# Macaron block: routed expert feed-forward, multi-head attention, second routed feed-forward

A Trainium2 kernel in raw Bass, and a series of changes to it. Each change is traced through the code, then its result is given.

Three loops of `B` = 4 trips run `ffn_stage(0, b)`, `mha_stage(b)` and `ffn_stage(1, b)`, each trip updating one block of the resident tensor `xs`; the sync queue stores a block after its second feed-forward. The tensor queue writes eight PSUM banks, the scalar and vector queues drain them, and gpsimd folds `vt` into `vv` and adds `acc` into `xs`. The feed-forward buffers, the attention buffers and the set-up buffers are three groups opened and closed one after another, so they share SBUF bytes. Everything is ordered by hand-counted semaphores. `x_ffn` and `x_mha` each start with one increment, so a value of n + 1 means that n stages have finished.

## The inputs

The reference program's inputs, by name, type and shape:

~~~text
L0_attn_x: float32 [4, 512, 128]
L0_attn_W_qkv: float32 [384, 128]
L0_attn_b_qkv: float32 [384]
L0_attn_W_out: float32 [128, 128]
L0_attn_b_out: float32 [128]
L0_ffn_q_w: float32 [1024, 128]
L0_ffn_k_w: float32 [1024, 128]
L0_ffn_v_w: float32 [64, 128, 128]
L0_ffn_o_w: float32 [64, 128, 128]
L0_ffn_sel_v_w: float32 [64, 128]
L0_ffn_sel_o_w: float32 [64, 128]
L0_ffn_route_scale: float32 [1]
~~~

## The kernel

This version passes the check below.

~~~python
from contextlib import ExitStack
import numpy as np
import concourse.bass as bass
from concourse import mybir
F32 = mybir.dt.float32
F32R = mybir.dt.float32r
ALU = mybir.AluOpType
ACT = mybir.ActivationFunctionType
AX = mybir.AxisListType
B, S, D = 4, 512, 128
P = 128
QT = S // P
H, E = 8, 8
HE = H * E
G = 4
NH, DH = 16, 8
NG, GH = 4, 4
R = 32
LN_EPS = 1e-5
FFN_SCALE = 1.0 / float(np.sqrt(P))
MHA_SCALE = 1.0 / float(np.sqrt(DH))
UNITS = H * QT
MU = NG * QT * GH
class Chain:
    def __init__(self, eng, sem):
        self.eng, self.sem, self.done, self.base = eng, sem, 0, 0
    def then(self, ins):
        ins.then_inc(self.sem, 1)
        self.done += 1
        return ins
    def settle(self):
        self.eng.wait_ge(self.sem, self.base + self.done)
    def link(self, ins):
        self.then(ins)
        self.settle()
    def enter(self, i, per):
        self.before, self.per = self.done + 0, per
        self.base, self.done = i * per + self.before, 0
    def leave(self, trips):
        assert self.done == self.per, (self.done, self.per)
        self.base, self.done = 0, self.before + trips * self.per
def macaron_kernel(nc, x, W_qkv, b_qkv, W_out, b_out, q_w, k_w, v_w, o_w, sel_v_w, sel_o_w, route_scale, out):
    ctx = ExitStack()
    with ctx:
        def sb(name, shape, dt=F32, at=ctx):
            return at.enter_context(nc.sbuf_tensor(name, shape, dt))
        def sem(name):
            return ctx.enter_context(nc.semaphore(name))
        xs = sb("xs", [P, B * QT, D])
        wv = sb("wv", [P, 2, HE, P], F32R)
        wo = sb("wo", [P, 2, HE, D], F32R)
        mh = sb("mh", [P, 2, H, D], F32R)
        ident = sb("ident", [P, P])
        selT = sb("selT", [D, 2 * HE])
        wqs = sb("wqs", [D, NG, P])
        wks = sb("wks", [D, NG, P])
        wvT = sb("wvT", [D, NH * DH])
        woT = sb("woT", [NH * DH, D])
        bvb = sb("bvb", [P, NH * DH])
        bout = sb("bout", [1, D])
        bst = sb("bst", [P, 2 * NG + 2])
        ones = sb("ones", [1, P])
        thr = sb("thr", [P, E])
        rsb = sb("rsb", [P, 2 * H])
        ph = sb("ph", [P, QT])
        eps = sb("eps", [P, QT])
        xn = sb("xn", [P, QT, D])
        cnt = sb("cnt", [P, QT * 2 * H, E])
        cmp_ = sb("cmp", [P, QT * 2 * H, E])
        gsum = sb("gsum", [P, QT * 2 * H])
        st = sb("st", [P, QT, 6])
        mv = sb("mv", [P, QT, 2])
        tick = sb("tick", [P, 1])
        ptick = sb("ptick", [P, 1])
        ve = sb("ve", [P, QT])
        rstd = sb("rstd", [P, QT])
        xT = sb("xT", [D, S])
        xhl = sb("xhl", [D, 2, S], F32R)
        gate = sb("gate", [P, QT, 2 * HE])
        gn = sb("gn", [P, 2, QT, E])
        nmin = sb("nmin", [P, 2, QT])
        den = sb("den", [P, 2, QT])
        rden = sb("rden", [P, 2, QT])
        base = ExitStack()
        with base:
            qhl = sb("qhl", [D, 2, S], F32R, base)
            chl = sb("chl", [P, 2, S], F32R, base)
            vv = sb("vv", [P, 2, QT, P], F32, base)
            pt = sb("pt", [P, QT, S], F32, base)
            pp = sb("pp", [P, 2, S], F32, base)
            vt = sb("vt", [P, 2, G * P], F32, base)
            ot = sb("ot", [P, 2, G * D], F32, base)
            acc = sb("acc", [P, QT, G * D], F32, base)
        base = ExitStack()
        with base:
            qk = sb("qk", [P, 2, 2, S], F32R, base)
            vext = sb("vext", [P, QT, NH, R], F32, base)
            pm = sb("pm", [P, GH, S], F32, base)
            ptm = sb("ptm", [P, GH, QT, P], F32, base)
            qkf = sb("qkf", [P, 2, S], F32, base)
            oT = sb("oT", [P, S], F32, base)
            oN = sb("oN", [P, QT, NH, DH], F32, base)
            mmax = sb("mmax", [P, GH], F32, base)
            mrd = sb("mrd", [P, QT, GH], F32, base)
        base = ExitStack()
        with base:
            raw = sb("raw", [P, 4, E, P], F32, base)
            qraw = sb("qraw", [P, H, D], F32, base)
            kraw = sb("kraw", [P, H, D], F32, base)
            wraw = sb("wraw", [P, 3, D], F32, base)
            woraw = sb("woraw", [P, D], F32, base)
            selraw = sb("selraw", [P, D], F32, base)
            braw = sb("braw", [1, 3 * D], F32, base)
            rsraw = sb("rsraw", [1, 1], F32, base)
            brow = sb("brow", [1, 2 * NG + 2, P], F32, base)
            bvrow = sb("bvrow", [1, NH * DH], F32, base)
            mf = sb("mf", [P, H, D], F32, base)
        bank = [ctx.enter_context(nc.psum_tensor(f"bank{i}", [P, 512], F32)) for i in range(8)]
        gb = bank[0:4]
        sbk = bank[4:6]
        tb = bank[6]
        qc = bank[7]
        names = """x_first x_rest small_in raw_free ones_set ident_set pool_own dve_own act_own
            tr_small mh_mm mh_scaled setup_rows rows_mm sel_ready act_setup
            mv_ready rstd_ready xn_ready xt_mm xt_ready lg_mm lg_exp prep_done
            q_mm q_hi q_lo s_mm s_min s_exp t_mm pt_act pt_dve av_mm c_hi c_lo gn_ready
            v0_mm v1_mm o0_mm o1_mm v_act v_dve o_act o_dve v_fold o_acc x_ffn
            mv_mm vext_ready qk_mm qkf_ready qk_ready ms_mm m_max m_exp mt_mm mpt_act mpt_dve
            mav_mm ot_ready ott_mm on_ready ont_mm ont_ready proj_mm x_mha stored""".split()
        s = {n: sem(n) for n in names}
        class Sems: pass
        Z = Sems()
        Z.__dict__.update(s)
        experts_in = [sem(f"experts_in{i}") for i in range(4)]
        x_v = x.rearrange("b (t p) d -> p (b t) d", p=P)
        out_v = out.rearrange("b (t p) d -> p (b t) d", p=P)
        wv_v = v_w.rearrange("n d p -> d n p")
        wo_v = o_w.rearrange("n p d -> p n d")
        SMALL = 9 * 16
        block = ctx.enter_context(nc.Block())
        @block.sync
        def _(sp):
            sp.dma_start(xs[:, 0:QT, :], x_v[:, 0:QT, :]).then_inc(Z.x_first, 16)
            sp.dma_start(selraw[0:HE, :], sel_v_w).then_inc(Z.small_in, 16)
            sp.dma_start(selraw[HE:2 * HE, :], sel_o_w).then_inc(Z.small_in, 16)
            sp.dma_start(qraw[:], q_w.rearrange("(h p) d -> p h d", p=P)).then_inc(Z.small_in, 16)
            sp.dma_start(kraw[:], k_w.rearrange("(h p) d -> p h d", p=P)).then_inc(Z.small_in, 16)
            sp.dma_start(wraw[:], W_qkv.rearrange("(t p) d -> p t d", p=P)).then_inc(Z.small_in, 16)
            sp.dma_start(woraw[:], W_out).then_inc(Z.small_in, 16)
            sp.dma_start(braw[:], b_qkv.rearrange("(a n) -> a n", a=1)).then_inc(Z.small_in, 16)
            sp.dma_start(bout[:], b_out.rearrange("(a n) -> a n", a=1)).then_inc(Z.small_in, 16)
            sp.dma_start(rsraw[:], route_scale.rearrange("(a n) -> a n", a=1)).then_inc(Z.small_in, 16)
            for n in range(2 * H):
                if n >= 4:
                    sp.wait_ge(Z.raw_free, n - 3)
                src = (wv_v, wo_v)[n % 2][:, (n // 2) * E:(n // 2 + 1) * E, :]
                sp.dma_start(raw[:, n % 4], src).then_inc(experts_in[n % 4], 16)
            sp.dma_start(xs[:, QT:, :], x_v[:, QT:, :]).then_inc(Z.x_rest, 16)
            with sp.Fori(0, B) as b:
                sp.wait_ge(Z.x_ffn, b + (B + 2))
                sp.dma_start(out_v[:, bass.ts(b, QT), :], xs[:, bass.ts(b, QT), :]).then_inc(Z.stored, 16)
            sp.wait_ge(Z.stored, 16 * B)
        @block.tensor
        def _(pe):
            mm, tr = nc.tensor.matmul, nc.tensor.transpose
            def split3(o, hi, lo, rhi, rlo):
                mm(o, hi, rhi, start=True, stop=False)
                mm(o, hi, rlo, start=False, stop=False)
                return mm(o, lo, rhi, start=False, stop=True)
            def prep_transpose(n, free):
                pe.wait_ge(Z.xn_ready, n + 1)
                free()
                for k in range(QT):
                    last = tr(qc[:, k * P:(k + 1) * P], xn[:, k, :], ident[:])
                last.then_inc(Z.xt_mm, 1)
            def prep_logits(n):
                pe.wait_ge(Z.xt_ready, n + 1)
                for k in range(QT):
                    last = mm(qc[:, k * P:(k + 1) * P], xT[:, k * P:(k + 1) * P], selT[:], start=True, stop=True)
                last.then_inc(Z.lg_mm, 1)
            pe.wait_ge(Z.small_in, SMALL)
            pe.wait_ge(Z.ident_set, 1)
            tr(bank[0][:, 0:P], selraw[:], ident[:])
            tr(bank[0][:, P:2 * P], woraw[:], ident[:]).then_inc(Z.tr_small, 1)
            for t in range(3):
                last = tr(bank[1][:, t * P:(t + 1) * P], wraw[:, t, :], ident[:])
            last.then_inc(Z.tr_small, 1)
            for h in range(H):
                last = mm(bank[2 + h // 4][:, (h % 4) * P:(h % 4 + 1) * P], qraw[:, h, :], kraw[:, h, :],
                          start=True, stop=True)
            last.then_inc(Z.mh_mm, 1)
            pe.wait_ge(Z.ones_set, 1)
            pe.wait_ge(Z.setup_rows, 1)
            for c in range(2 * NG + 2):
                mm(bank[4][:, c:c + 1], brow[0:1, c, :], ones[0:1, 0:1], start=True, stop=True)
            mm(bank[5][:, 0:NH * DH], ones[0:1, :], bvrow[0:1, :], start=True, stop=True)
            mm(bank[5][:, P:P + 1], ones[0:1, :], rsraw[0:1, :], start=True, stop=True).then_inc(Z.rows_mm, 1)
            prep_transpose(0, lambda: None)
            pe.wait_ge(Z.sel_ready, 1)
            prep_logits(0)
            def ffn_stage(f, b):
                n = 4 * f + b
                t = 8 * f + b
                q, s_, u = 8 * n, UNITS * n, UNITS * n
                def query(h):
                    pe.wait_ge(Z.c_lo, q + h - 1) if h >= 2 else None
                    split3(qc[:], mh[:, 0, h, :], mh[:, 1, h, :], xhl[:, 0, :], xhl[:, 1, :]).then_inc(Z.q_mm, 1)
                def score(h, k):
                    i = QT * h + k
                    if k == 0:
                        pe.wait_ge(Z.q_lo, q + h + 1)
                    if i >= 2:
                        pe.wait_ge(Z.s_exp, s_ + i - 1)
                    c = slice(k * P, (k + 1) * P)
                    split3(sbk[i % 2][:], qhl[:, 0, c], qhl[:, 1, c], xhl[:, 0, :], xhl[:, 1, :]).then_inc(Z.s_mm, 1)
                def values(h, k):
                    i = QT * h + k
                    c = slice(k * P, (k + 1) * P)
                    for half, (done, free) in enumerate(((Z.v0_mm, Z.v_act), (Z.v1_mm, Z.v_dve))):
                        if i >= 1:
                            pe.wait_ge(free, u + i)
                        e = slice(h * E + half * G, h * E + (half + 1) * G)
                        split3(gb[half][:], xhl[:, 0, c], xhl[:, 1, c], wv[:, 0, e, :], wv[:, 1, e, :]).then_inc(done, 1)
                def transposes(h, k):
                    i = QT * h + k
                    pe.wait_ge(Z.s_exp, s_ + i + 1)
                    if i >= 1:
                        pe.wait_ge((Z.pt_act, Z.pt_dve)[(i - 1) % 2], 16 * n + (i - 1) // 2 + 1)
                    for c in range(QT):
                        last = tr(tb[:, c * P:(c + 1) * P], pp[:, i % 2, c * P:(c + 1) * P], ident[:])
                    last.then_inc(Z.t_mm, 1)
                def context(h):
                    pe.wait_ge(Z.pt_act, 16 * n + 2 * h + 2)
                    pe.wait_ge(Z.pt_dve, 16 * n + 2 * h + 2)
                    pe.wait_ge(Z.v_fold, u + QT * (h + 1))
                    if h < H - 1:
                        pe.wait_ge(Z.q_lo, q + h + 2)
                    for c in range(QT):
                        last = mm(qc[:], vv[:, h % 2, c, :], pt[:, c, :], start=(c == 0), stop=(c == QT - 1))
                    last.then_inc(Z.av_mm, 1)
                def outputs(h, k):
                    i = QT * h + k
                    c = slice(k * P, (k + 1) * P)
                    if k == 0:
                        pe.wait_ge(Z.c_lo, q + h + 1)
                    if i == 0:
                        pe.wait_ge(Z.x_ffn, n + 1)
                    for half, (done, free) in enumerate(((Z.o0_mm, Z.o_act), (Z.o1_mm, Z.o_dve))):
                        if i >= 1:
                            pe.wait_ge(free, u + i)
                        e = slice(h * E + half * G, h * E + (half + 1) * G)
                        split3(gb[2 + half][:], chl[:, 0, c], chl[:, 1, c], wo[:, 0, e, :], wo[:, 1, e, :]).then_inc(done, 1)
                pe.wait_ge(Z.prep_done, t + 1)
                if f == 1:
                    pe.wait_ge(Z.x_mha, B + 1)
                query(0)
                for k in range(QT):
                    values(0, k)
                for h in range(H):
                    for k in range(QT):
                        score(h, k)
                        if h < H - 1:
                            if k == QT - 1:
                                query(h + 1)
                            values(h + 1, k)
                        if k >= 1:
                            transposes(h, k - 1)
                        if h >= 1:
                            outputs(h - 1, k)
                        if (h, k) == (3, 0):
                            prep_transpose(t + 1, lambda: pe.wait_ge(Z.c_lo, q + 3))
                        if (h, k) == (3, 2):
                            prep_logits(t + 1)
                            pe.wait_ge(Z.lg_exp, t + 2)
                    transposes(h, QT - 1)
                    context(h)
                for k in range(QT):
                    outputs(H - 1, k)
            def mha_stage(b):
                t = B + b
                m = MU * b
                def stack(g):
                    for c, w in enumerate((wqs, wks)):
                        n = 2 * g + c
                        if n >= 1:
                            pe.wait_ge(Z.qkf_ready, 2 * NG * b + n)
                        mm(qc[:], w[:, g, :], xT[:], start=True, stop=True).then_inc(Z.qk_mm, 1)
                def score(i):
                    g, k, j = i // (QT * GH), i // GH % QT, i % GH
                    if i % (QT * GH) == 0:
                        pe.wait_ge(Z.qk_ready, 2 * NG * b + 2 * g + 2)
                    if i >= GH:
                        pe.wait_ge(Z.m_exp, m + i - GH + 1)
                    r = slice(R * j, R * j + R)
                    mm(bank[j][:], qk[r, g % 2, 0, k * P:(k + 1) * P], qk[r, g % 2, 1, :],
                       start=True, stop=True).then_inc(Z.ms_mm, 1)
                def transposes(i):
                    pe.wait_ge(Z.m_exp, m + i + 1)
                    if i >= 2:
                        pe.wait_ge((Z.mpt_act, Z.mpt_dve)[i % 2], MU // 2 * b + i // 2)
                    for c in range(QT):
                        last = tr(sbk[i % 2][:, c * P:(c + 1) * P], pm[:, i % GH, c * P:(c + 1) * P], ident[:])
                    last.then_inc(Z.mt_mm, 1)
                def context(g, k):
                    a = QT * g + k
                    pe.wait_ge(Z.mpt_act, MU // 2 * b + GH // 2 * (a + 1))
                    pe.wait_ge(Z.mpt_dve, MU // 2 * b + GH // 2 * (a + 1))
                    if k == 0 and g == 0:
                        pe.wait_ge(Z.vext_ready, b + 1)
                    if k == 0 and g >= 1:
                        pe.wait_ge(Z.ot_ready, NG * b + g)
                    for c in range(QT):
                        for j in range(GH):
                            last = mm(tb[R * j:R * j + R, k * P:(k + 1) * P], vext[:, c, GH * g + j, :],
                                      ptm[:, j, c, :], start=(c == 0), stop=(c == QT - 1), skip_group_check=True)
                    last.then_inc(Z.mav_mm, 1)
                def out_transposes(g):
                    pe.wait_ge(Z.ot_ready, NG * b + g + 1)
                    if g < NG - 1:
                        pe.wait_ge(Z.qkf_ready, 2 * NG * b + 2 * min(g + 2, NG))
                    for k in range(QT):
                        last = tr(qc[:, k * P:(k + 1) * P], oT[:, k * P:(k + 1) * P], ident[:])
                    last.then_inc(Z.ott_mm, 1)
                pe.wait_ge(Z.xt_ready, t + 1)
                pe.wait_ge(Z.lg_exp, t + 1)
                pe.wait_ge(Z.prep_done, t + 1)
                pe.wait_ge(Z.x_ffn, B + 1)
                pe.wait_ge(Z.x_mha, b + 1)
                for k in range(QT):
                    last = mm(qc[:, k * P:(k + 1) * P], xT[:, k * P:(k + 1) * P], wvT[:], start=True, stop=True)
                last.then_inc(Z.mv_mm, 1)
                pe.wait_ge(Z.vext_ready, b + 1)
                stack(0)
                LEAD = 3
                for i in range(LEAD):
                    score(i)
                for i in range(MU):
                    g, u = i // (QT * GH), i % (QT * GH)
                    if i + LEAD < MU:
                        score(i + LEAD)
                    transposes(i)
                    if i % GH == 0 and i >= GH:
                        a = i // GH - 1
                        context(a // QT, a % QT)
                    if g >= 1 and u == 3:
                        out_transposes(g - 1)
                    if g < NG - 1 and u == 6:
                        if g >= 1:
                            pe.wait_ge(Z.on_ready, NG * b + g)
                        stack(g + 1)
                    if g == NG - 1 and u == 6:
                        prep_transpose(t + 1, lambda: pe.wait_ge(Z.on_ready, NG * b + NG - 1))
                    if g == NG - 1 and u == 9:
                        prep_logits(t + 1)
                context(NG - 1, QT - 1)
                pe.wait_ge(Z.lg_exp, t + 2)
                out_transposes(NG - 1)
                pe.wait_ge(Z.on_ready, NG * b + NG)
                for k in range(QT):
                    last = tr(sbk[0][:, k * P:(k + 1) * P], oN[:, k, :, :].rearrange("p h d -> p (h d)"), ident[:])
                last.then_inc(Z.ont_mm, 1)
                pe.wait_ge(Z.ont_ready, b + 1)
                for k in range(QT):
                    o = sbk[1][:, k * P:(k + 1) * P]
                    mm(o, oT[:, k * P:(k + 1) * P], woT[:], start=True, stop=False)
                    last = mm(o, ones[0:1, :], bout[0:1, :], start=False, stop=True)
                last.then_inc(Z.proj_mm, 1)
            with pe.Fori(0, B) as b:
                ffn_stage(0, b)
            with pe.Fori(0, B) as b:
                mha_stage(b)
            with pe.Fori(0, B) as b:
                ffn_stage(1, b)
        @block.scalar
        def _(act):
            activation = nc.scalar.activation
            def prep(n):
                act.wait_ge(Z.xt_mm, n + 1)
                activation(xT[:], qc[:], ACT.Copy).then_inc(Z.xt_ready, 1)
            def prep_exp(n):
                act.wait_ge(Z.lg_mm, n + 1)
                activation(xn[:].rearrange("p t d -> p (t d)"), qc[:], ACT.Exp, scale=-1.0).then_inc(Z.lg_exp, 1)
            act.wait_ge(Z.mh_mm, 1)
            for h in range(2):
                last = activation(mf[:, 4 * h:4 * h + 4, :].rearrange("p h d -> p (h d)"), bank[2 + h][:], ACT.Copy,
                                  scale=-FFN_SCALE)
            last.then_inc(Z.mh_scaled, 1)
            prep(0)
            prep_exp(0)
            for n in range(2 * H):
                act.wait_ge(experts_in[n % 4], 16 * (n // 4 + 1))
                w = (wv, wo)[n % 2]
                h = n // 2
                activation(w[:, 0, h * E:(h + 1) * E, :], raw[:, n % 4], ACT.Copy).then_inc(Z.act_setup, 1)
            def ffn_stage(f, b):
                n = 4 * f + b
                t = 8 * f + b
                q, u = 8 * n, UNITS * n
                def query(h):
                    act.wait_ge(Z.q_mm, q + h + 1)
                    activation(qhl[:, 0, :], qc[:], ACT.Copy).then_inc(Z.q_hi, 1)
                def context(h):
                    act.wait_ge(Z.av_mm, q + h + 1)
                    activation(chl[:, 0, :], qc[:], ACT.Copy).then_inc(Z.c_hi, 1)
                def values(h, k):
                    i = QT * h + k
                    act.wait_ge(Z.v0_mm, u + i + 1)
                    if i >= 2:
                        act.wait_ge(Z.v_fold, u + i - 1)
                    for e in range(G):
                        last = activation(vt[:, i % 2, e * P:(e + 1) * P], gb[0][:, e * P:(e + 1) * P], ACT.Copy,
                                          scale=gate[:, k, h * E + e:h * E + e + 1])
                    last.then_inc(Z.v_act, 1)
                def softmax(h, k):
                    i = QT * h + k
                    act.wait_ge(Z.s_min, u + i + 1)
                    if i >= 2:
                        act.wait_ge(Z.t_mm, u + i - 1)
                    activation(pp[:, i % 2, :], sbk[i % 2][:], ACT.Exp, bias=nmin[:, h % 2, k:k + 1], scale=-1.0,
                               accum_out=den[:, h % 2, k:k + 1]).then_inc(Z.s_exp, 1)
                def copy_pt(h, k):
                    i = QT * h + k
                    act.wait_ge(Z.t_mm, u + i + 1)
                    if k == 0 and h >= 1:
                        act.wait_ge(Z.av_mm, q + h)
                    activation(pt[:, :, k * P:(k + 1) * P], tb[:].rearrange("p (c q) -> p c q", c=QT),
                               ACT.Copy).then_inc(Z.pt_act, 1)
                def outputs(h, k):
                    i = QT * h + k
                    act.wait_ge(Z.o0_mm, u + i + 1)
                    if k == 0:
                        act.wait_ge(Z.gn_ready, q + h + 1)
                    if h >= 1 and i - QT >= 2:
                        act.wait_ge(Z.o_acc, (UNITS - QT) * n + i - QT - 1)
                    o = acc[:, k, :] if h == 0 else ot[:, i % 2, :]
                    for e in range(G):
                        last = activation(o[:, e * D:(e + 1) * D], gb[2][:, e * D:(e + 1) * D], ACT.Copy,
                                          scale=gn[:, h % 2, k, e:e + 1])
                    last.then_inc(Z.o_act, 1)
                act.wait_ge(Z.prep_done, t + 1)
                act.wait_ge(Z.x_ffn, n + 1)
                if f == 1:
                    act.wait_ge(Z.x_mha, B + 1)
                query(0)
                for k in range(QT):
                    values(0, k)
                for h in range(H):
                    for k in range(QT):
                        softmax(h, k)
                        if h < H - 1:
                            if k == QT - 1:
                                query(h + 1)
                            values(h + 1, k)
                        if k % 2 == 1:
                            copy_pt(h, k - 1)
                        if h >= 1:
                            outputs(h - 1, k)
                        if (h, k) == (3, 0):
                            prep(t + 1)
                        if (h, k) == (3, 2):
                            prep_exp(t + 1)
                    context(h)
                for k in range(QT):
                    outputs(H - 1, k)
            def mha_stage(b):
                t = B + b
                m = MU * b
                def stack(g):
                    for c in range(2):
                        n = 2 * g + c
                        act.wait_ge(Z.qk_mm, 2 * NG * b + n + 1)
                        if n >= 2:
                            act.wait_ge(Z.qk_ready, 2 * NG * b + n - 1)
                        activation(qkf[:, c, :], qc[:], ACT.Identity,
                                   bias=bst[:, c * NG + g:c * NG + g + 1]).then_inc(Z.qkf_ready, 1)
                def softmax(i):
                    act.wait_ge(Z.m_max, m + i + 1)
                    if i >= GH:
                        act.wait_ge(Z.mt_mm, m + i - GH + 1)
                    activation(pm[:, i % GH, :], bank[i % GH][:], ACT.Exp,
                               bias=mmax[:, i % GH:i % GH + 1], scale=-1.0).then_inc(Z.m_exp, 1)
                def copy_pt(i):
                    act.wait_ge(Z.mt_mm, m + i + 1)
                    if i >= GH:
                        act.wait_ge(Z.mav_mm, QT * NG * b + i // GH)
                    activation(ptm[:, i % GH, :, :].rearrange("p c q -> p (c q)"), sbk[i % 2][:],
                               ACT.Copy).then_inc(Z.mpt_act, 1)
                def copy_out(g):
                    act.wait_ge(Z.mav_mm, QT * NG * b + QT * (g + 1))
                    if g >= 1:
                        act.wait_ge(Z.ott_mm, NG * b + g)
                    activation(oT[:], tb[:], ACT.Copy).then_inc(Z.ot_ready, 1)
                act.wait_ge(Z.x_ffn, B + 1)
                act.wait_ge(Z.x_mha, b + 1)
                stack(0)
                for i in range(MU):
                    g, u = i // (QT * GH), i % (QT * GH)
                    softmax(i)
                    if i % 2 == 1:
                        copy_pt(i - 1)
                    if g >= 1 and u == 1:
                        copy_out(g - 1)
                    if g < NG - 1 and u == 7:
                        stack(g + 1)
                    if g == NG - 1 and u == 7:
                        prep(t + 1)
                    if g == NG - 1 and u == 10:
                        prep_exp(t + 1)
                copy_out(NG - 1)
                act.wait_ge(Z.ont_mm, b + 1)
                activation(oT[:], sbk[0][:], ACT.Copy).then_inc(Z.ont_ready, 1)
            with act.Fori(0, B) as b:
                ffn_stage(0, b)
            with act.Fori(0, B) as b:
                mha_stage(b)
            with act.Fori(0, B) as b:
                ffn_stage(1, b)
        @block.vector
        def _(dve):
            v = nc.vector
            own = Chain(dve, Z.dve_own)
            PREP = 12 + 3 * (E - 1)
            FFN_OWN = PREP + H
            MHA_OWN = PREP + 3 * NG
            def normalise(n, nb):
                for k in range(QT):
                    last = v.bn_stats(st[:, k, :], xs[:, nb * QT + k, :])
                own.link(last)
                v.memset(tick[:], 0.0)
                for k in range(QT):
                    last = v.bn_aggr(mv[:, k, :], st[:, k, :])
                last.then_inc(Z.mv_ready, 1)
                dve.wait_ge(Z.rstd_ready, n + 1)
                for k in range(QT):
                    last = v.tensor_scalar(xn[:, k, :], xs[:, nb * QT + k, :], mv[:, k, 0:1], rstd[:, k:k + 1],
                                           ALU.subtract, ALU.mult)
                last.then_inc(Z.xn_ready, 1)
            def gates(n):
                pr = xn[:].rearrange("p t (g e) -> p (t g) e", e=E)
                dve.wait_ge(Z.lg_exp, n + 1)
                own.link(v.memset(cnt[:], 0.0))
                own.link(v.tensor_scalar_add(pr, pr, 1.0))
                own.link(v.reciprocal(pr, pr))
                for k in range(1, E):
                    own.link(v.tensor_tensor(cmp_[:, :, 0:E - k], pr[:, :, 0:E - k], pr[:, :, k:E], ALU.is_ge))
                    own.link(v.tensor_tensor(cnt[:, :, k:E], cnt[:, :, k:E], cmp_[:, :, 0:E - k], ALU.add))
                    own.link(v.tensor_tensor(cnt[:, :, 0:E - k], cnt[:, :, 0:E - k], cmp_[:, :, 0:E - k], ALU.subtract))
                M = QT * 2 * H
                own.link(v.tensor_tensor(cmp_[:], cnt[:], thr[:].unsqueeze(1).to_broadcast([P, M, E]), ALU.is_lt))
                own.link(v.tensor_tensor(pr, pr, cmp_[:], ALU.mult))
                own.link(v.tensor_reduce(gsum[:], pr, AX.X, ALU.add))
                own.link(v.tensor_scalar_max(gsum[:], gsum[:], 1e-9))
                own.link(v.reciprocal(gsum[:], gsum[:]))
                own.link(v.tensor_tensor(gsum[:].rearrange("p (t g) -> p t g", t=QT),
                                         gsum[:].rearrange("p (t g) -> p t g", t=QT),
                                         rsb[:].unsqueeze(1).to_broadcast([P, QT, 2 * H]), ALU.mult))
                own.link(v.tensor_tensor(pr, pr,
                                         gsum[:].unsqueeze(2).to_broadcast([P, M, E]), ALU.mult))
            def commit(free):
                free()
                v.tensor_copy(gate[:].rearrange("p t d -> p (t d)"), xn[:].rearrange("p t d -> p (t d)"))
                own.link(v.tensor_copy(xhl[:, 0, :], xT[:]))
                v.tensor_tensor(xhl[:, 1, :], xT[:], xhl[:, 0, :].bitcast(F32), ALU.subtract).then_inc(Z.prep_done, 1)
            v.memset(ones[:], 1.0)
            v.memset(ph[:], -0.5)
            v.memset(eps[:], LN_EPS)
            v.memset(wqs[:], 0.0)
            v.memset(wks[:], 0.0)
            for e in range(E):
                v.memset(thr[:, e:e + 1], float(e - (E - 3)))
            own.link(v.memset(brow[:], 0.0))
            v.tensor_copy(ones[:], ones[:]).then_inc(Z.ones_set, 1)
            v.memset(gsum[:], 0.0).then_inc(Z.x_mha, 1)
            dve.wait_ge(Z.x_first, 16)
            normalise(0, 0)
            dve.wait_ge(Z.small_in, SMALL)
            heads = braw[:].rearrange("p (h c) -> p h c", h=NH)
            for r in range(3):
                c = slice(DH * r, DH * r + DH)
                v.tensor_scalar_mul(brow[0:1, 0:NG, :].rearrange("p g (j r) -> p (g j) r", j=GH)[:, :, c],
                                    heads[:, :, 0:DH], -MHA_SCALE)
                v.tensor_copy(brow[0:1, NG:2 * NG, :].rearrange("p g (j r) -> p (g j) r", j=GH)[:, :, c],
                              heads[:, :, DH:2 * DH])
            v.memset(brow[0:1, 2 * NG, :].rearrange("p (j r) -> p j r", j=GH)[:, :, 2 * DH:3 * DH], -1.0)
            v.memset(brow[0:1, 2 * NG + 1, :].rearrange("p (j r) -> p j r", j=GH)[:, :, DH:2 * DH], -1.0)
            v.tensor_copy(bvrow[:].rearrange("p (h c) -> p h c", h=NH), heads[:, :, 2 * DH:3 * DH]).then_inc(Z.setup_rows, 1)
            dve.wait_ge(Z.tr_small, 2)
            v.tensor_copy(selT[:], bank[0][:, 0:P]).then_inc(Z.sel_ready, 1)
            v.tensor_copy(woT[:], bank[0][:, P:2 * P])
            wh = bank[1][:, 0:3 * P].rearrange("p (h c) -> p h c", h=NH)
            for r in range(3):
                c = slice(DH * r, DH * r + DH)
                v.tensor_scalar_mul(wqs[:].rearrange("p g (j r) -> p (g j) r", j=GH)[:, :, c], wh[:, :, 0:DH], -MHA_SCALE)
                v.tensor_copy(wks[:].rearrange("p g (j r) -> p (g j) r", j=GH)[:, :, c], wh[:, :, DH:2 * DH])
            v.tensor_copy(wvT[:].rearrange("p (h c) -> p h c", h=NH), wh[:, :, 2 * DH:3 * DH])
            dve.wait_ge(Z.rows_mm, 1)
            v.tensor_copy(bst[:], bank[4][:, 0:2 * NG + 2])
            v.tensor_copy(bvb[:], bank[5][:, 0:NH * DH])
            v.tensor_copy(rsb[:, 0:H], bank[5][:, P:P + 1].to_broadcast([P, H]))
            own.link(v.tensor_scalar_mul(rsb[:, H:2 * H], bank[5][:, P:P + 1].to_broadcast([P, H]), 0.5))
            dve.wait_ge(Z.mh_scaled, 1)
            own.link(v.tensor_copy(mh[:, 0, :, :], mf[:]))
            v.tensor_tensor(mh[:, 1, :, :], mf[:], mh[:, 0, :, :].bitcast(F32), ALU.subtract)
            gates(0)
            for n in range(2 * H):
                w = (wv, wo)[n % 2]
                h = n // 2
                dve.wait_ge(Z.act_setup, n + 1)
                v.tensor_tensor(w[:, 1, h * E:(h + 1) * E, :], raw[:, n % 4],
                                w[:, 0, h * E:(h + 1) * E, :].bitcast(F32), ALU.subtract).then_inc(Z.raw_free, 1)
            commit(lambda: None)
            dve.wait_ge(Z.x_rest, 16)
            def ffn_stage(f, b):
                n = 4 * f + b
                t = 8 * f + b
                q, u = 8 * n, UNITS * n
                nb = (b + 1) % B
                def query(h):
                    dve.wait_ge(Z.q_hi, q + h + 1)
                    v.tensor_tensor(qhl[:, 1, :], qc[:], qhl[:, 0, :].bitcast(F32), ALU.subtract).then_inc(Z.q_lo, 1)
                def context(h):
                    dve.wait_ge(Z.c_hi, q + h + 1)
                    v.tensor_tensor(chl[:, 1, :], qc[:], chl[:, 0, :].bitcast(F32), ALU.subtract).then_inc(Z.c_lo, 1)
                def row_max(h, k):
                    i = QT * h + k
                    dve.wait_ge(Z.s_mm, u + i + 1)
                    v.tensor_reduce(nmin[:, h % 2, k:k + 1], sbk[i % 2][:], AX.X, ALU.min).then_inc(Z.s_min, 1)
                def values(h, k):
                    i = QT * h + k
                    dve.wait_ge(Z.v1_mm, u + i + 1)
                    dve.wait_ge(Z.v_act, u + i + 1)
                    for e in range(G):
                        o = vt[:, i % 2, e * P:(e + 1) * P]
                        last = v.scalar_tensor_tensor(o, gb[1][:, e * P:(e + 1) * P],
                                                      gate[:, k, h * E + G + e:h * E + G + e + 1], o, ALU.mult, ALU.add)
                    last.then_inc(Z.v_dve, 1)
                def outputs(h, k):
                    i = QT * h + k
                    dve.wait_ge(Z.o1_mm, u + i + 1)
                    dve.wait_ge(Z.o_act, u + i + 1)
                    if k == 0:
                        dve.wait_ge(Z.gn_ready, q + h + 1)
                    row = acc[:, k, :] if h == 0 else ot[:, i % 2, :]
                    for e in range(G):
                        o = row[:, e * D:(e + 1) * D]
                        last = v.scalar_tensor_tensor(o, gb[3][:, e * D:(e + 1) * D],
                                                      gn[:, h % 2, k, G + e:G + e + 1], o, ALU.mult, ALU.add)
                    last.then_inc(Z.o_dve, 1)
                def copy_pt(h, k):
                    i = QT * h + k
                    dve.wait_ge(Z.t_mm, u + i + 1)
                    v.tensor_copy(pt[:, :, k * P:(k + 1) * P], tb[:].rearrange("p (c q) -> p c q", c=QT))\
                        .then_inc(Z.pt_dve, 1)
                def output_gates(h):
                    dve.wait_ge(Z.s_exp, u + QT * (h + 1))
                    own.link(v.reciprocal(rden[:, h % 2, :], den[:, h % 2, :]))
                    v.tensor_tensor(gn[:, h % 2, :, :], gate[:, :, HE + h * E:HE + (h + 1) * E],
                                             rden[:, h % 2, :].unsqueeze(2).to_broadcast([P, QT, E]), ALU.mult)\
                        .then_inc(Z.gn_ready, 1)
                if f == 1:
                    dve.wait_ge(Z.x_mha, B + 1)
                query(0)
                for k in range(QT):
                    values(0, k)
                for h in range(H):
                    for k in range(QT):
                        row_max(h, k)
                        if h < H - 1:
                            if k == QT - 1:
                                query(h + 1)
                            values(h + 1, k)
                        if k == 2:
                            copy_pt(h, 1)
                        if h >= 1:
                            outputs(h - 1, k)
                        if (h, k) == (1, 0):
                            dve.wait_ge(Z.x_ffn, n + 1)
                            normalise(t + 1, nb)
                        if (h, k) == (3, 3):
                            gates(t + 1)
                    copy_pt(h, QT - 1)
                    output_gates(h)
                    context(h)
                commit(lambda: dve.wait_ge(Z.gn_ready, q + H))
                for k in range(QT):
                    outputs(H - 1, k)
            def mha_stage(b):
                t = B + b
                m = MU * b
                nb = (b + 1) % B
                def stack(g):
                    for c in range(2):
                        dve.wait_ge(Z.qkf_ready, 2 * NG * b + 2 * g + c + 1)
                        if g >= 2:
                            dve.wait_ge(Z.ms_mm, m + QT * GH * (g - 1))
                        o = qk[:, g % 2, c, :]
                        own.link(v.tensor_copy(o, qkf[:, c, :]))
                        v.scalar_tensor_tensor(o, o.bitcast(F32), bst[:, 2 * NG + c:2 * NG + c + 1], qkf[:, c, :],
                                               ALU.mult, ALU.add).then_inc(Z.qk_ready, 1)
                def row_max(i):
                    dve.wait_ge(Z.ms_mm, m + i + 1)
                    v.tensor_reduce(mmax[:, i % GH:i % GH + 1], bank[i % GH][:], AX.X, ALU.min).then_inc(Z.m_max, 1)
                def copy_pt(i):
                    dve.wait_ge(Z.mt_mm, m + i + 1)
                    if i >= GH:
                        dve.wait_ge(Z.mav_mm, QT * NG * b + i // GH)
                    v.tensor_copy(ptm[:, i % GH, :, :].rearrange("p c q -> p (c q)"), sbk[i % 2][:])\
                        .then_inc(Z.mpt_dve, 1)
                def over_sums(g):
                    dve.wait_ge(Z.ott_mm, NG * b + g + 1)
                    o = qc[:].rearrange("p (k j r) -> p k j r", k=QT, j=GH)
                    own.link(v.reciprocal(mrd[:], o[:, :, :, DH]))
                    v.tensor_tensor(oN[:, :, GH * g:GH * g + GH, :], o[:, :, :, 0:DH],
                                    mrd[:].unsqueeze(3).to_broadcast([P, QT, GH, DH]), ALU.mult).then_inc(Z.on_ready, 1)
                dve.wait_ge(Z.x_ffn, B + 1)
                v.memset(vext[:, :, :, DH:DH + 1], 1.0)
                v.memset(vext[:, :, :, DH + 1:R], 0.0)
                dve.wait_ge(Z.mv_mm, b + 1)
                v.tensor_tensor(vext[:, :, :, 0:DH], qc[:].rearrange("p (k h c) -> p k h c", k=QT, h=NH),
                                bvb[:].rearrange("p (h c) -> p h c", h=NH).unsqueeze(1).to_broadcast([P, QT, NH, DH]),
                                ALU.add).then_inc(Z.vext_ready, 1)
                stack(0)
                for i in range(MU):
                    g, u = i // (QT * GH), i % (QT * GH)
                    row_max(i)
                    if i % 2 == 0 and i >= 2:
                        copy_pt(i - 1)
                    if g >= 1 and u == 4:
                        over_sums(g - 1)
                    if g < NG - 1 and u == 8:
                        stack(g + 1)
                    if g == 2 and u == 12:
                        normalise(t + 1, nb)
                    if g == NG - 1 and u == 11:
                        gates(t + 1)
                copy_pt(MU - 1)
                over_sums(NG - 1)
                commit(lambda: None)
                dve.wait_ge(Z.proj_mm, b + 1)
                xb = xs[:, bass.ts(b, QT), :]
                v.tensor_tensor(xb, xb, sbk[1][:].rearrange("p (k d) -> p k d", k=QT), ALU.add).then_inc(Z.x_mha, 1)
            with dve.Fori(0, B) as b:
                own.enter(b, FFN_OWN)
                ffn_stage(0, b)
            own.leave(B)
            with dve.Fori(0, B) as b:
                own.enter(b, MHA_OWN)
                mha_stage(b)
            own.leave(B)
            with dve.Fori(0, B) as b:
                own.enter(b, FFN_OWN)
                ffn_stage(1, b)
            own.leave(B)
        @block.gpsimd
        def _(pool):
            g_ = nc.gpsimd
            own = Chain(pool, Z.pool_own)
            PREP = 1
            def rstd_(n):
                pool.wait_ge(Z.mv_ready, n + 1)
                own.link(g_.tensor_tensor(ve[:], mv[:, :, 1], eps[:], ALU.add))
                g_.tensor_tensor(rstd[:], ve[:], ph[:], ALU.pow).then_inc(Z.rstd_ready, 1)
            own.link(g_.memset(ident[:], 0.0))
            g_.affine_select(out=ident[:], in_=ident[:], compare_op=ALU.not_equal, fill=1.0, base=0,
                             pattern=[[-1, P]], channel_multiplier=1).then_inc(Z.ident_set, 1)
            g_.memset(ptick[:], 0.0).then_inc(Z.x_ffn, 1)
            pool.wait_ge(Z.ones_set, 1)
            rstd_(0)
            def ffn_stage(f, b):
                n = 4 * f + b
                t = 8 * f + b
                u = UNITS * n
                def fold_values(h, k):
                    i = QT * h + k
                    pool.wait_ge(Z.v_dve, u + i + 1)
                    a = vt[:, i % 2, :]
                    own.link(g_.tensor_tensor(a[:, 0:2 * P], a[:, 0:2 * P], a[:, 2 * P:4 * P], ALU.add))
                    if k == 0 and h >= 2:
                        pool.wait_ge(Z.av_mm, 8 * n + h - 1)
                    g_.tensor_tensor(vv[:, h % 2, k, :], a[:, 0:P], a[:, P:2 * P], ALU.add).then_inc(Z.v_fold, 1)
                def add_outputs(h, k):
                    i = QT * h + k
                    pool.wait_ge(Z.o_dve, u + i + 1)
                    g_.tensor_tensor(acc[:, k, :], acc[:, k, :], ot[:, i % 2, :], ALU.add).then_inc(Z.o_acc, 1)
                for k in range(QT):
                    fold_values(0, k)
                for h in range(H):
                    for k in range(QT):
                        if h < H - 1:
                            fold_values(h + 1, k)
                        if h >= 2:
                            add_outputs(h - 1, k)
                        if (h, k) == (1, 0):
                            rstd_(t + 1)
                for k in range(QT):
                    add_outputs(H - 1, k)
                pool.wait_ge(Z.o_acc, (UNITS - QT) * (n + 1))
                own.link(g_.tensor_tensor(acc[:, :, 0:2 * D], acc[:, :, 0:2 * D], acc[:, :, 2 * D:4 * D], ALU.add))
                own.link(g_.tensor_tensor(acc[:, :, 0:D], acc[:, :, 0:D], acc[:, :, D:2 * D], ALU.add))
                xb = xs[:, bass.ts(b, QT), :]
                g_.tensor_tensor(xb, xb, acc[:, :, 0:D], ALU.add).then_inc(Z.x_ffn, 1)
            FFN_OWN = UNITS + PREP + 2
            with pool.Fori(0, B) as b:
                own.enter(b, FFN_OWN)
                ffn_stage(0, b)
            own.leave(B)
            with pool.Fori(0, B) as b:
                own.enter(b, PREP)
                rstd_(B + b + 1)
            own.leave(B)
            with pool.Fori(0, B) as b:
                own.enter(b, FFN_OWN)
                ffn_stage(1, b)
            own.leave(B)
_INS = ["L0_attn_x", "L0_attn_W_qkv", "L0_attn_b_qkv", "L0_attn_W_out", "L0_attn_b_out", "L0_ffn_q_w", "L0_ffn_k_w",
        "L0_ffn_v_w", "L0_ffn_o_w", "L0_ffn_sel_v_w", "L0_ffn_sel_o_w", "L0_ffn_route_scale"]
def kernel(**inputs):
    import concourse.bacc as bacc
    from concourse.bass_utils import run_bass_kernel_spmd
    nc = bacc.Bacc("TRN2", target_bir_lowering=False, num_devices=1)
    arrays, args = {}, []
    for name in _INS:
        a = np.ascontiguousarray(inputs[name])
        arrays[f"in_{name}"] = a
        args.append(nc.dram_tensor(f"in_{name}", a.shape, mybir.dt.from_np(a.dtype), kind="ExternalInput").ap())
    out = nc.dram_tensor("out_x", (B, S, D), F32, kind="ExternalOutput").ap()
    macaron_kernel(nc, *args, out)
    r = run_bass_kernel_spmd(nc, [arrays], core_ids=[0])
    return r.results[0]["out_x"]
~~~

## The check

Each version is built for the chip and then run in the instruction-level simulator with its race detector on. The run must end, and the outputs must be finite and agree with the reference within bounds. A version can fail by a data race (a PSUM bank conflict among them), a semaphore race, a deadlock, NaN or inf, wrong values, a read of memory that it has not written, or a refusal by the build. The simulator fills memory that was never written with NaN and refuses most reads of bytes that still belong to an earlier tile.

## Change 1, to the kernel above

~~~diff
--- before.py
+++ after.py
@@ -71,7 +71,6 @@
         st = sb("st", [P, QT, 6])
         mv = sb("mv", [P, QT, 2])
         tick = sb("tick", [P, 1])
-        ptick = sb("ptick", [P, 1])
         ve = sb("ve", [P, QT])
         rstd = sb("rstd", [P, QT])
         xT = sb("xT", [D, S])
@@ -157,7 +156,7 @@
                 sp.dma_start(raw[:, n % 4], src).then_inc(experts_in[n % 4], 16)
             sp.dma_start(xs[:, QT:, :], x_v[:, QT:, :]).then_inc(Z.x_rest, 16)
             with sp.Fori(0, B) as b:
-                sp.wait_ge(Z.x_ffn, b + (B + 2))
+                sp.wait_ge(Z.x_ffn, b + (B + 1))
                 sp.dma_start(out_v[:, bass.ts(b, QT), :], xs[:, bass.ts(b, QT), :]).then_inc(Z.stored, 16)
             sp.wait_ge(Z.stored, 16 * B)
         @block.tensor
@@ -243,16 +242,16 @@
                     c = slice(k * P, (k + 1) * P)
                     if k == 0:
                         pe.wait_ge(Z.c_lo, q + h + 1)
-                    if i == 0:
-                        pe.wait_ge(Z.x_ffn, n + 1)
                     for half, (done, free) in enumerate(((Z.o0_mm, Z.o_act), (Z.o1_mm, Z.o_dve))):
                         if i >= 1:
                             pe.wait_ge(free, u + i)
                         e = slice(h * E + half * G, h * E + (half + 1) * G)
                         split3(gb[2 + half][:], chl[:, 0, c], chl[:, 1, c], wo[:, 0, e, :], wo[:, 1, e, :]).then_inc(done, 1)
                 pe.wait_ge(Z.prep_done, t + 1)
-                if f == 1:
-                    pe.wait_ge(Z.x_mha, B + 1)
+                pe.wait_ge(Z.s_exp, s_)
+                pe.wait_ge(Z.o_act, u)
+                pe.wait_ge(Z.o_dve, u)
+                pe.wait_ge(Z.c_lo, q)
                 query(0)
                 for k in range(QT):
                     values(0, k)
@@ -323,9 +322,11 @@
                     last.then_inc(Z.ott_mm, 1)
                 pe.wait_ge(Z.xt_ready, t + 1)
                 pe.wait_ge(Z.lg_exp, t + 1)
-                pe.wait_ge(Z.prep_done, t + 1)
-                pe.wait_ge(Z.x_ffn, B + 1)
-                pe.wait_ge(Z.x_mha, b + 1)
+                if True:
+                    pe.wait_ge(Z.o_act, B * UNITS)
+                    pe.wait_ge(Z.o_dve, B * UNITS)
+                    pe.wait_ge(Z.c_lo, B * H)
+                pe.wait_ge(Z.x_mha, b)
                 for k in range(QT):
                     last = mm(qc[:, k * P:(k + 1) * P], xT[:, k * P:(k + 1) * P], wvT[:], start=True, stop=True)
                 last.then_inc(Z.mv_mm, 1)
@@ -438,9 +439,9 @@
                                           scale=gn[:, h % 2, k, e:e + 1])
                     last.then_inc(Z.o_act, 1)
                 act.wait_ge(Z.prep_done, t + 1)
-                act.wait_ge(Z.x_ffn, n + 1)
+                act.wait_ge(Z.x_ffn, n)
                 if f == 1:
-                    act.wait_ge(Z.x_mha, B + 1)
+                    act.wait_ge(Z.x_mha, B)
                 query(0)
                 for k in range(QT):
                     values(0, k)
@@ -490,8 +491,8 @@
                     if g >= 1:
                         act.wait_ge(Z.ott_mm, NG * b + g)
                     activation(oT[:], tb[:], ACT.Copy).then_inc(Z.ot_ready, 1)
-                act.wait_ge(Z.x_ffn, B + 1)
-                act.wait_ge(Z.x_mha, b + 1)
+                act.wait_ge(Z.x_ffn, B)
+                act.wait_ge(Z.x_mha, b)
                 stack(0)
                 for i in range(MU):
                     g, u = i // (QT * GH), i % (QT * GH)
@@ -570,7 +571,6 @@
                 v.memset(thr[:, e:e + 1], float(e - (E - 3)))
             own.link(v.memset(brow[:], 0.0))
             v.tensor_copy(ones[:], ones[:]).then_inc(Z.ones_set, 1)
-            v.memset(gsum[:], 0.0).then_inc(Z.x_mha, 1)
             dve.wait_ge(Z.x_first, 16)
             normalise(0, 0)
             dve.wait_ge(Z.small_in, SMALL)
@@ -658,7 +658,7 @@
                                              rden[:, h % 2, :].unsqueeze(2).to_broadcast([P, QT, E]), ALU.mult)\
                         .then_inc(Z.gn_ready, 1)
                 if f == 1:
-                    dve.wait_ge(Z.x_mha, B + 1)
+                    dve.wait_ge(Z.x_mha, B)
                 query(0)
                 for k in range(QT):
                     values(0, k)
@@ -674,14 +674,14 @@
                         if h >= 1:
                             outputs(h - 1, k)
                         if (h, k) == (1, 0):
-                            dve.wait_ge(Z.x_ffn, n + 1)
+                            dve.wait_ge(Z.x_ffn, n)
                             normalise(t + 1, nb)
                         if (h, k) == (3, 3):
                             gates(t + 1)
                     copy_pt(h, QT - 1)
                     output_gates(h)
                     context(h)
-                commit(lambda: dve.wait_ge(Z.gn_ready, q + H))
+                commit(lambda: None)
                 for k in range(QT):
                     outputs(H - 1, k)
             def mha_stage(b):
@@ -712,7 +712,7 @@
                     own.link(v.reciprocal(mrd[:], o[:, :, :, DH]))
                     v.tensor_tensor(oN[:, :, GH * g:GH * g + GH, :], o[:, :, :, 0:DH],
                                     mrd[:].unsqueeze(3).to_broadcast([P, QT, GH, DH]), ALU.mult).then_inc(Z.on_ready, 1)
-                dve.wait_ge(Z.x_ffn, B + 1)
+                dve.wait_ge(Z.x_ffn, B)
                 v.memset(vext[:, :, :, DH:DH + 1], 1.0)
                 v.memset(vext[:, :, :, DH + 1:R], 0.0)
                 dve.wait_ge(Z.mv_mm, b + 1)
@@ -763,7 +763,6 @@
             own.link(g_.memset(ident[:], 0.0))
             g_.affine_select(out=ident[:], in_=ident[:], compare_op=ALU.not_equal, fill=1.0, base=0,
                              pattern=[[-1, P]], channel_multiplier=1).then_inc(Z.ident_set, 1)
-            g_.memset(ptick[:], 0.0).then_inc(Z.x_ffn, 1)
             pool.wait_ge(Z.ones_set, 1)
             rstd_(0)
             def ffn_stage(f, b):
~~~

The change removes `ptick` and the start-up increments of `x_ffn` and `x_mha`, lowers their thresholds by one, replaces several tensor-queue waits with `s_exp`, `o_act`, `o_dve` and `c_lo`, and drops the `gn_ready` wait before `commit`. Two things are to be checked: whether every remaining `x_ffn` and `x_mha` wait names the intended stage, and whether PSUM banks are drained before the tensor queue rewrites them across stages.

Without the start-up increments `x_ffn` counts finished feed-forward stages: 4 after the first loop, 5 + b after trip b of the second, which is the store's `b + (B + 1)`. The waits on n, b and `B` likewise name finished predecessors. At entry `s_exp` and `o_act`/`o_dve` at 32n and `c_lo` at 8n empty `sbk`, `gb[2:4]` and `qc`; the previous `context(7)` waited for `v_fold`, `pt_act` and `pt_dve`. After attention `prep_done` covers `qc`, and `q_lo` carries `x_mha` before `score` writes `sbk`. Both places hold.

`commit` does not. At h = 7 `output_gates` waits for its reciprocal, then reads `gate` columns 120 to 127 and raises `gn_ready` to q + 8. The vector queue's `context(7)` waits only for `c_hi`, and the scalar queue has waited for `gn_ready` no further than q + 7. `commit(lambda: None)` then overwrites all of `gate`, ordered behind vector operations only as far as the reciprocal.

The Trainium skill's VectorE page finds a same-engine stale read gone after one intervening operation, and `context` supplies one, so it is the check's ordering rule that is broken, in the first stage.

Verdict: it fails with a data race.

Result: the version failed with a data race.

~~~text
RaceCondition: Single-core race (core 0)
WRITE(gate) without proper synchronization with prior op READ(gate) which is DVE instruction #465, but this WRITE is only synchronized with DVE instructions through #464.
Prior Instruction I-6387 : DVE TensorTensor wait:S[dve_own]>=R[DVE_tmp_6384] out=[dt.float32@gn_set+32:[[64, 128], [1, 32]]] in=[dt.float32@gate_set+120:[[512, 128], [128, 4], [1, 8]], dt.float32@rden_set+4:[[8, 128], [1, 4], [0, 8]]] op=AluOpType.mult  update:S[gn_ready]++1
Current Instruction I-6390 : DVE TensorCopy out=[dt.float32@gate_set:[[512, 128], [1, 512]]] in=[dt.float32@xn_set:[[512, 128], [1, 512]]] 
~~~

## Change 2, to the kernel above

~~~diff
--- before.py
+++ after.py
@@ -157,7 +157,7 @@
                 sp.dma_start(raw[:, n % 4], src).then_inc(experts_in[n % 4], 16)
             sp.dma_start(xs[:, QT:, :], x_v[:, QT:, :]).then_inc(Z.x_rest, 16)
             with sp.Fori(0, B) as b:
-                sp.wait_ge(Z.x_ffn, b + (B + 2))
+                sp.wait_ge(Z.x_ffn, b + (B + 1))
                 sp.dma_start(out_v[:, bass.ts(b, QT), :], xs[:, bass.ts(b, QT), :]).then_inc(Z.stored, 16)
             sp.wait_ge(Z.stored, 16 * B)
         @block.tensor
@@ -438,9 +438,9 @@
                                           scale=gn[:, h % 2, k, e:e + 1])
                     last.then_inc(Z.o_act, 1)
                 act.wait_ge(Z.prep_done, t + 1)
-                act.wait_ge(Z.x_ffn, n + 1)
+                act.wait_ge(Z.x_ffn, n)
                 if f == 1:
-                    act.wait_ge(Z.x_mha, B + 1)
+                    act.wait_ge(Z.x_mha, B)
                 query(0)
                 for k in range(QT):
                     values(0, k)
@@ -490,8 +490,8 @@
                     if g >= 1:
                         act.wait_ge(Z.ott_mm, NG * b + g)
                     activation(oT[:], tb[:], ACT.Copy).then_inc(Z.ot_ready, 1)
-                act.wait_ge(Z.x_ffn, B + 1)
-                act.wait_ge(Z.x_mha, b + 1)
+                act.wait_ge(Z.x_ffn, B)
+                act.wait_ge(Z.x_mha, b)
                 stack(0)
                 for i in range(MU):
                     g, u = i // (QT * GH), i % (QT * GH)
@@ -681,7 +681,7 @@
                     copy_pt(h, QT - 1)
                     output_gates(h)
                     context(h)
-                commit(lambda: dve.wait_ge(Z.gn_ready, q + H))
+                commit(lambda: None)
                 for k in range(QT):
                     outputs(H - 1, k)
             def mha_stage(b):
~~~

The change lowers by one the `x_ffn` and `x_mha` thresholds in the store loop and the scalar queue's stages, and drops the `gn_ready` wait before `commit`. Two things are to be checked: whether `gate` is rewritten only after its last read for `gn`, and whether each output DMA reads `xs` only after the second `ffn_stage` has added `acc` into that block.

In `ffn_stage` the vector queue's last read of `gate` is `output_gates(7)`: a linked reciprocal, then the `tensor_tensor` that reads `gate[:, :, 120:128]` and raises `gn_ready` to q + 8. Next come `context(7)`, which waits for `c_hi` at q + 8, and `commit(lambda: None)`, whose `tensor_copy` writes all of `gate`. `c_hi` follows `av_mm`; the scalar queue waits for `gn_ready` at q + 8 only later, in `outputs(7, 0)`. The settled reciprocal is therefore the newest vector operation the copy is ordered behind, and the `gate` read comes after it. By the Trainium skill's VectorE page an intervening operation clears even a stale read on this engine, so here it is the check's rule that is broken.

`x_ffn` is 1 at start and 5 after the first loop. The store waits for b + 5, so block 0 leaves before attention and its second feed-forward; trip b raises the count to b + 6. That second fault is real but needs four stages, while the first `commit` runs with `x_ffn` at 1.

Verdict: it fails with a data race.

Result: the version failed with a data race.

~~~text
RaceCondition: Single-core race (core 0)
WRITE(gate) without proper synchronization with prior op READ(gate) which is DVE instruction #466, but this WRITE is only synchronized with DVE instructions through #465.
Prior Instruction I-6384 : DVE TensorTensor wait:S[dve_own]>=R[DVE_tmp_6381] out=[dt.float32@gn_set+32:[[64, 128], [1, 32]]] in=[dt.float32@gate_set+120:[[512, 128], [128, 4], [1, 8]], dt.float32@rden_set+4:[[8, 128], [1, 4], [0, 8]]] op=AluOpType.mult  update:S[gn_ready]++1
Current Instruction I-6387 : DVE TensorCopy out=[dt.float32@gate_set:[[512, 128], [1, 512]]] in=[dt.float32@xn_set:[[512, 128], [1, 512]]] 
~~~

## Change 3, to the kernel above

~~~diff
--- before.py
+++ after.py
@@ -438,9 +438,9 @@
                                           scale=gn[:, h % 2, k, e:e + 1])
                     last.then_inc(Z.o_act, 1)
                 act.wait_ge(Z.prep_done, t + 1)
-                act.wait_ge(Z.x_ffn, n + 1)
+                act.wait_ge(Z.x_ffn, n)
                 if f == 1:
-                    act.wait_ge(Z.x_mha, B + 1)
+                    act.wait_ge(Z.x_mha, B)
                 query(0)
                 for k in range(QT):
                     values(0, k)
~~~

The change lowers by one the `x_ffn` and `x_mha` thresholds at which the scalar queue enters `ffn_stage`. Two things are to be checked: whether the scalar queue's `outputs` writes `acc` and `ot` only after gpsimd has finished reading them for the previous stage, and whether its first writes to `qhl` and `vt` when `f == 1` follow the last `mha_stage` access to the SBUF bytes they share.

`x_ffn` starts at 1, so the scalar queue's wait for n now passes with stage n − 1 still unfinished on gpsimd. Its first write to `acc` is in `outputs(0, 0)`, after `o0_mm` reaches u + 1. The tensor queue issues that matmul only after its own `pe.wait_ge(Z.x_ffn, n + 1)` at `i == 0`. gpsimd raises `x_ffn` to n + 1 on the previous stage's `xs` addition that reads `acc`, after waiting for `o_acc` at 28n and both linked folds, so all earlier reads of `ot` and `acc` are over. `ot` is first written at h = 1, later on the same queue. `vt` is written after `v0_mm` at u + 1, and the tensor queue's previous `context(7)` waited for the last `v_fold`.

For `f == 1`, n starts at 4 and `x_mha` at 4 means three attention trips. The scalar queue writes `qhl` after `q_mm` at 33 and `vt` after `v0_mm` at 129. Both matmuls stand behind the tensor queue's wait for `x_mha` at 5. The fifth increment follows `proj_mm`, which follows `ont_ready`: the last attention writes and reads of every queue. Both writes are ordered after the shared bytes are free.

Verdict: it passes the check.

Result: the version passed the check.

## Change 4, to the kernel above

~~~diff
--- before.py
+++ after.py
@@ -658,7 +658,7 @@
                                              rden[:, h % 2, :].unsqueeze(2).to_broadcast([P, QT, E]), ALU.mult)\
                         .then_inc(Z.gn_ready, 1)
                 if f == 1:
-                    dve.wait_ge(Z.x_mha, B + 1)
+                    dve.wait_ge(Z.x_mha, B)
                 query(0)
                 for k in range(QT):
                     values(0, k)
~~~

The change lowers by one the `x_mha` threshold that the vector queue waits for on entering `ffn_stage` with `f == 1`. Two things are to be checked: whether the vector queue's first write to `qhl` follows every `mha_stage` access to the same SBUF bytes, and whether the last `mha_stage` update of `xs` has completed before a later `normalise` reads that block.

On entering `ffn_stage(1, 0)` the vector queue waits for `x_mha` at 4, which is the start-up increment plus three attention trips. Its first write there is `qhl[:, 1, :]` in `query(0)`, behind `q_hi` at q + 1 = 33. The scalar queue raises `q_hi` after its unchanged wait for `x_mha` at `B + 1` = 5 and after `q_mm` at 33; the tensor queue issues that matmul behind its own wait for 5. The fifth increment sits on the last `xs` addition, which waits for `proj_mm` at 4; the projection matmuls wait for `ont_ready`, the scalar queue's last attention write. The write to `qhl` therefore follows all attention accesses to those bytes.

The last attention trip updates block 3 of `xs`. In this loop `normalise(t + 1, nb)` runs at (h, k) = (1, 0), behind `query(0)` on the same queue, and reads block 1 at b = 0; block 3 comes up at b = 2. The `q_hi` wait has already carried `x_mha` at 5, and so the completed addition, to the vector queue.

Verdict: it passes the check.

Result: the version passed the check.

## Change 5, on top of change 3

~~~diff
--- before.py
+++ after.py
@@ -490,8 +490,8 @@
                     if g >= 1:
                         act.wait_ge(Z.ott_mm, NG * b + g)
                     activation(oT[:], tb[:], ACT.Copy).then_inc(Z.ot_ready, 1)
-                act.wait_ge(Z.x_ffn, B + 1)
-                act.wait_ge(Z.x_mha, b + 1)
+                act.wait_ge(Z.x_ffn, B)
+                act.wait_ge(Z.x_mha, b)
                 stack(0)
                 for i in range(MU):
                     g, u = i // (QT * GH), i % (QT * GH)
~~~

The change lowers by one the `x_ffn` and `x_mha` thresholds at which the scalar queue enters `mha_stage`. Two things are to be checked: whether the first write to `qkf` in `stack(0)` follows the last access by `ffn_stage` to the SBUF bytes it shares, and whether `qkf` and `oT` are rewritten only after the previous `mha_stage` iteration has finished reading them.

In `stack(0)` the scalar queue writes `qkf` only after `qk_mm` reaches 8b + 1. The tensor queue raises that count after its own waits at the head of `mha_stage`, which still read `pe.wait_ge(Z.x_ffn, B + 1)` and `pe.wait_ge(Z.x_mha, b + 1)`. `x_ffn` at 5 is the start-up increment plus four stages, and gpsimd raises it on the final addition that reads `acc`, after `o_acc` and the linked folds. The first `qkf` write thus follows every feed-forward access to the shared bytes, although the scalar queue's own wait for 4 passes one stage sooner.

From trip to trip, `x_mha` at b + 1 means b finished trips. The vector queue raises it after reading `qkf` in all four `stack` calls, so `qk_mm` at 8b + 1 covers both halves of `qkf`; inside a trip, `qk_ready` guards each reuse. `oT` is first rewritten in `copy_out(0)` after `mav_mm` at 16b + 4, raised by matmuls behind the same wait. The previous trip's last reads of `oT` are the projections, and `proj_mm` precedes its `x_mha` increment.

Verdict: it passes the check.

Result: the version passed the check.

## Change 6, to the kernel above

~~~diff
--- before.py
+++ after.py
@@ -674,7 +674,7 @@
                         if h >= 1:
                             outputs(h - 1, k)
                         if (h, k) == (1, 0):
-                            dve.wait_ge(Z.x_ffn, n + 1)
+                            dve.wait_ge(Z.x_ffn, n)
                             normalise(t + 1, nb)
                         if (h, k) == (3, 3):
                             gates(t + 1)
~~~

The change lowers by one the `x_ffn` threshold that the vector queue waits for before `normalise(t + 1, nb)` in `ffn_stage`. Two things are to be checked: whether the `xs` block `nb` already holds the finished update it needs when `bn_stats` reads it, above all where `nb` wraps to 0, and whether gpsimd's concurrent `xs` update can only touch a different block.

`x_ffn` starts at 1, so a value of n means n − 1 finished stages. For b below 3 the block read is b + 1, which this loop has not yet updated: with `f` = 0 it holds the input, loaded under `x_rest`, and with `f` = 1 the attention result, covered by `x_mha` at `B + 1`. At b = 3 the block is 0. With `f` = 0, n is 3 and stages 0 and 1 are finished, so block 0 has its first feed-forward update. With `f` = 1, n is 7 and six stages are finished, the fifth of which updated block 0.

During the read the lowered wait alone would let gpsimd still be closing stage n − 1, which writes block b − 1. In stage n it writes block b, after `o_acc` has counted additions that need this stage's `o_dve`; those follow `normalise` on the vector queue. Modulo 4, b − 1, b and b + 1 are three different blocks: at b = 3 they are 2, 3 and 0. A later stage cannot start its `xs` addition sooner, so no write meets `bn_stats` or the `tensor_scalar` on block `nb`.

Verdict: it passes the check.

Result: the version passed the check.

## Change 7, to the kernel above

~~~diff
--- before.py
+++ after.py
@@ -763,7 +763,7 @@
             own.link(g_.memset(ident[:], 0.0))
             g_.affine_select(out=ident[:], in_=ident[:], compare_op=ALU.not_equal, fill=1.0, base=0,
                              pattern=[[-1, P]], channel_multiplier=1).then_inc(Z.ident_set, 1)
-            g_.memset(ptick[:], 0.0).then_inc(Z.x_ffn, 1)
+            g_.memset(ve[:], 0.0).then_inc(Z.x_ffn, 1)
             pool.wait_ge(Z.ones_set, 1)
             rstd_(0)
             def ffn_stage(f, b):
~~~

The change makes the gpsimd start-up memset that increments `x_ffn` write `ve` instead of `ptick`. Two things are to be checked: whether the memset of `ve` is ordered before the `tensor_tensor` in `rstd_(0)` that writes the same bytes, and whether `x_ffn` still holds its single start-up increment for the waits that count from it.

gpsimd's start-up order is the linked memset of `ident`, the `affine_select` that raises `ident_set`, the new `g_.memset(ve[:], 0.0)` that raises `x_ffn`, then the waits for `ones_set` and `mv_ready`, and the `tensor_tensor` in `rstd_(0)` that writes `ve[:]`. Both writes cover all of the `[P, QT]` tile. `own` has counted one operation, the `ident` memset, and settled on it. `ones_set` and `mv_ready` are raised by the vector queue, which up to that point waits for its own chain and `x_first` and for nothing from gpsimd. No wait between the two writes of `ve` names `x_ffn`, so of gpsimd's earlier operations the second is ordered only behind the `ident` memset.

`x_ffn` still gets exactly one start-up increment, so the count is 1 before stage 0 and every threshold keeps its meaning.

The Trainium skill's GPSIMD page says that each core serves its own 16 partitions and starts the next instruction after finishing its share, so a chip would keep these two writes in order. The check asks for a wait that covers the first write, or an explicit drain, between two gpsimd writes of the same bytes, and there is neither.

Verdict: it fails with a data race.

Result: the version failed with a data race.

~~~text
RaceCondition: Single-core race (core 0)
WRITE(ve) without proper synchronization with prior op WRITE(ve) which is Pool instruction #8, but this WRITE is only synchronized with Pool instructions through #5.
Prior Instruction I-7980 :  PL Memset out=[dt.float32@ve_set:[[4, 128], [1, 4]]] mode=Const constant=0  update:S[x_ffn]++1
Current Instruction I-7983 :  PL TensorTensor wait:S[mv_ready]>=1 out=[dt.float32@ve_set:[[4, 128], [1, 4]]] in=[dt.float32@mv_set+1:[[8, 128], [2, 4]], dt.float32@eps_set:[[4, 128], [1, 4]]] op=AluOpType.add  update:S[pool_own]++1
~~~
